# A change to a kernel

A Trainium2 kernel in raw Bass. Each change is traced through the code before it is run; then its result is given, and at the end why.

## The inputs

From the reference program:

~~~python
kernel_name = 'mk_flamingo_gated_d1_seqx_r4_957b65'
~~~

The reference program's inputs, by name, type and shape:

~~~text
x: float32 [4, 512, 512]
ctx_2048: float32 [4, 1601, 512]
g_xattn: float32 [1]
g_ffn: float32 [1]
L0_xattn_q_w: float32 [512, 512]
L0_xattn_q_b: float32 [512]
L0_xattn_k_w: float32 [512, 512]
L0_xattn_k_b: float32 [512]
L0_xattn_v_w: float32 [512, 512]
L0_xattn_v_b: float32 [512]
L0_xattn_k_img_w: float32 [512, 512]
L0_xattn_k_img_b: float32 [512]
L0_xattn_v_img_w: float32 [512, 512]
L0_xattn_v_img_b: float32 [512]
L0_xattn_o_w: float32 [512, 512]
L0_xattn_o_b: float32 [512]
L0_xattn_norm_q_w: float32 [512]
L0_xattn_norm_k_w: float32 [512]
L0_xattn_norm_k_img_w: float32 [512]
L0_ffn_w_gate: float32 [512, 8]
L0_ffn_w_gate_up: float32 [8, 512, 512]
L0_ffn_w_down: float32 [8, 256, 512]
L0_ffn_w_sh_gate_up: float32 [512, 2048]
L0_ffn_w_sh_down: float32 [1024, 512]
~~~

## The kernel

This version passes the check below. Parts that the changes do not touch are left out, as marked.

~~~python
import numpy as np
from contextlib import ExitStack
import concourse.bass as bass
from concourse import mybir
F32 = mybir.dt.float32
F32R = mybir.dt.float32r
U32 = mybir.dt.uint32
ACT = mybir.ActivationFunctionType
ALU = mybir.AluOpType
AX = mybir.AxisListType
NB = 4
D = 512
LQ = 512
# ... lines 14 to 20 left out
NE = 8
NG = 4 * NB
NT = 4 * NB
CAP = NB * LQ
NBLK = 2 * CAP // 256 + NE - 1
# ... lines 26 to 31 left out
def program(nc, ap, ctx):
    pe, dve, act, pool, sp = nc.tensor, nc.vector, nc.scalar, nc.gpsimd, nc.sync
    def sem(name):
        return ctx.enter_context(nc.semaphore(name))
    def sb(stack, name, shape, dt):
        return stack.enter_context(nc.sbuf_tensor(name, shape, dt))
    def mm3(out, ah, al, bh, bl, first, last):
        pe.matmul(out, ah, bh, start=first, stop=False)
        pe.matmul(out, ah, bl, start=False, stop=False)
        return pe.matmul(out, al, bh, start=False, stop=last)
    ps = ctx.enter_context(nc.psum_tensor("ps", [128, 8, 512], F32))
    KHd = nc.dram_tensor("KHd", (D, NCOL), F32).ap()
    KLd = nc.dram_tensor("KLd", (D, NCOL), F32).ap()
# ... lines 45 to 47 left out
    Xg = nc.dram_tensor("Xg", (NE * CAP, D), F32).ap()
# ... lines 49 to 51 left out
    ident = sb(ctx, "ident", [128, 128], F32)
    acc = sb(ctx, "acc", [128, NT, D], F32)
    tg = sb(ctx, "tg", [128, 2], F32)
    gin = sb(ctx, "gin", [128, 2], F32)
    st3 = sb(ctx, "st3", [128, NT, 12], F32)
    Kst = [sb(ctx, "Kst0", [128, 4, NKP], F32R)]
    Qst = [sb(ctx, "Qst0", [128, 4, LQ], F32R)]
# ... lines 59 to 61 left out
    p12 = ExitStack()
# ... lines 63 to 92 left out
    p_ra, d_ra = sem("p_ra"), sem("d_ra")
    d_mx, a_mh = sem("d_mx"), sem("a_mh")
    d_add = sem("d_add")
    p_sc, a_exp = sem("p_sc"), sem("a_exp")
    p_pv, p_tot = sem("p_pv"), sem("p_tot")
# ... lines 98 to 100 left out
    a_txt, d_oi, d_img, g_oi, d_inv = sem("a_txt"), sem("d_oi"), sem("d_img"), sem("g_oi"), sem("d_inv")
    a_ath, g_atl = sem("a_ath"), sem("g_atl")
    d_st3 = sem("d_st3")
    d_last = sem("d_last")
    s_den = sem("s_den")
    d_rs, a_rs = sem("d_rs"), sem("a_rs")
    s_gu = sem("s_gu")
    a_early, d_early = sem("a_early"), sem("d_early")
    s_zero = sem("s_zero")
    p_xt, a_xt, d_xt, d_xn3 = sem("p_xt"), sem("a_xt"), sem("d_xt"), sem("d_xn3")
# ... lines 111 to 117 left out
    s_scat = [sem(f"s_scat{i}") for i in range(NB)]
# ... lines 119 to 137 left out
    LAG = 3
# ... lines 139 to 177 left out
    Vg = [sb(p2, "Vg0", [128, NKT, 128], F32)]
    ones = sb(p2, "ones", [128, 32], F32)
    P = [sb(p2, f"P{i}", [128, 4, LQ], F32) for i in range(4)]
# ... lines 181 to 189 left out
    rt2 = sb(p2, "rt", [128, 2, D], F32)
    ot2 = sb(p2, "ot", [128, 2, D], F32)
# ... lines 192 to 240 left out
    def load_keys(G, part, rows=(0, 1, 2), first=0, last=1280):
        s, t0, i0 = G % 2, TEXT_AT[G // 4], IMAGE_AT[G // 4]
        pieces = [(first, last, t0 + first)] if part == 0 else [(1280, NTXT, t0 + 1280), (NTXT, NK, i0), (NK, NKP, i0 + NIMG - 1)]
        for r in rows:
            p0, d = 32 * r, (KHd, KHd, KLd)[r]
# ... lines 246 to 249 left out
        for p0, d in ((0, QHd), (32, QLd), (64, QHd)):
# ... lines 251 to 355 left out
    def pe_transposed(src, rows, n):
# ... lines 357 to 360 left out
        for g in range(4):
            ins = pe.transpose(ps[:, bank, 128 * g:128 * g + rows], src[:, 128 * g:128 * g + 128], ident[:rows, :rows])
# ... lines 363 to 368 left out
    def pe_mrow(bank):
        for qt in range(4):
            ins = pe.transpose(ps[0:8, bank, 128 * qt:128 * qt + 128], mx[:, qt].rearrange("p k j -> p (k j)"), ident[:])
        ins.then_inc(p_ra, 1)
    def pe_project():
# ... lines 374 to 376 left out
        def project(item, rows, ah, al, wh, wl):
# ... lines 378 to 380 left out
            for kk in range(4):
# ... lines 382 to 384 left out
                ins = mm3(ps[:rows, 2 + m % 4, :], ah[:, kk, :], al[:, kk, :], wh[:, kk, :], wl[:, kk, :], kk == 0, kk == 3)
# ... lines 386 to 396 left out
        ra = 0
        def units(i, part):
            nonlocal ra
            first, last = units_behind(i - LAG - 1), units_behind(i - LAG)
# ... lines 401 to 554 left out
    def dve_project():
# ... lines 556 to 628 left out
        def units(i, part):
            first, last = units_behind(i - LAG - 1), units_behind(i - LAG)
# ... lines 631 to 689 left out
    def pool_project():
# ... lines 691 to 694 left out
        def chunk_low(n):
# ... lines 696 to 699 left out
            pool.tensor_tensor(cl[:, n % 3, :, 0:c1 - c0], craw[:, n % 3, :, 0:c1 - c0], ch[:, n % 2, :, 0:c1 - c0].bitcast(F32), ALU.subtract).then_inc(g_cl, 1)
# ... lines 701 to 716 left out
    pe_project()
    act_project()
# ... lines 719 to 727 stand in the diff
    UNITS = (7, 6, 4, 6, 5, 6, 6, 5, 6, 5, 6, 2, 0)
    PLAN = [[1] * n + [0] * (7 - n) for n in UNITS]
    def exp_no(G, kt, j):
        return 52 * G + 4 * kt + j + 1
    def pv_no(G, kt):
        return 14 * G + (kt + 1 if kt < 10 else kt + 2)
# ... lines 734 to 739 stand in the diff
    def a_high(G):
        return aTh[:, G % 4, :] if G < 12 else Qst[1 if G < 14 else 2][:, 2 * (G % 2), :]
    def a_low(G):
        return aTl[:, G % 4, :] if G < 12 else Qst[1 if G < 14 else 2][:, 2 * (G % 2) + 1, :]
    def slot(G, kt):
        return (NKT * G + kt) % 4
# ... lines 746 to 749 left out
    def sp_attend():
# ... lines 751 to 754 left out
        for step in range(NSTEP):
# ... lines 756 to 774 left out
            if 1 <= G < NG:
                rt = rt2[:, pG % 2, :]
# ... lines 777 to 785 left out
                if kt == 7:
                    sp.wait_ge(s_den, 112 * pG + 48)
                    for j in range(4):
                        sp.dma_start(rt[32 * j:32 * j + 32, :], Rd[j].partition_broadcast(32)).then_inc(s_den, 16)
            if kt == 5 and G + 2 < NG:
                sp.wait_ge(p_sc, exp_no(G, 4, 3))
                load_keys(G + 2, 0, last=640)
            if kt == 10 and G + 2 < NG:
                sp.wait_ge(p_sc, exp_no(G, 9, 3))
                load_keys(G + 2, 0, first=640)
            if kt == 12 and G + 2 < NG:
                sp.wait_ge(p_sc, exp_no(G, 12, 3))
# ... lines 798 to 800 left out
    def pe_heads(bank, w, pt, p0, p1_, first, last):
        for j in range(4):
            ins = pe.matmul(ps[32 * j:32 * j + 32, bank, :], w(j), pt[p0:p1_, j, :], start=first, stop=last, tile_position=(p0, 32 * j))
        return ins
    def pe_project_tile(b, t, bank):
        for kk in range(4):
# ... lines 807 to 812 stand in the diff
        def ra_bank():
            if ra >= 68:
                pe.wait_ge(d_ra, ra - 2)
            return BANKS_RA[(ra - 65) % 3]
        def units(G, m, n):
            nonlocal ra
            for i in range(m, m + n):
# ... lines 820 to 825 left out
                pe_max_unit(G, i, ra, ra_bank())
                ra += 1
        def score(G, kt, j):
            s, m = G % 2, 128 if kt < 12 else 65
            e = exp_no(G, kt, j)
# ... lines 831 to 840 left out
            if e > 3:
                pe.wait_ge(a_exp, e - 3)
            pe.matmul(ps[:m, 2 + (e - 1) % 3, :], Kst[s][0:100, j, 128 * kt:128 * kt + m], Qst[G % 3][0:100, j, :],
                      start=True, stop=True).then_inc(p_sc, 1)
        def weigh(G, kt, p0, p1_, first, last):
# ... lines 846 to 851 left out
                    pe.wait_ge(a_tr, NTR)
                    pe.wait_ge(d_tr, NTR)
# ... lines 854 to 860 stand in the diff
        def both_halves_of_10(G):
            pt = P[slot(G, 10)]
            pe.wait_ge(a_txt, 2 * G + 1)
            pe.wait_ge(d_img, 2 * G) if G else pe.wait_ge(d_ones, 1)
            for j in range(4):
                tot = pe.matmul(ps[32 * j:32 * j + 32, 7, :], ones[0:64, :], pt[0:64, j, :],
# ... lines 867 to 869 left out
            tot.then_inc(p_tot, 1)
            pv.then_inc(p_pv, 1)
        def image(G):
            weigh(G, 11, 0, 128, False, False)
            weigh(G, 12, 0, 65, False, True)
# ... lines 875 to 881 stand in the diff
        for step in range(NSTEP):
            G, kt = divmod(step, NKT)
# ... lines 884 to 914 left out
            if kt == 12:
                both_halves_of_10(G)
                if more:
                    pe.wait_ge(d_mx, G + 2)
                    pe.wait_ge(d_ra, ra)
                    pe_mrow(BANKS_RA[(ra - 65) % 3])
                    ra += 1
# ... lines 922 to 928 left out
            if G in PROJECTED and kt in (4, 6, 8, 10):
                b = PROJECTED[G]
                if kt == 4:
                    pe.wait_ge(a_ath, 4 * b + 4)
                    pe.wait_ge(g_atl, 4 * b + 4)
                    if b == 0:
# ... lines 935 to 949 stand in the diff
            m = 128 if kt < 12 else 65
            if j == 0 and NKT * G + kt >= 4:
                fG, fk = divmod(NKT * G + kt - 4, NKT)
                act.wait_ge(p_pv, pv_no(fG, fk))
                if fG == NG - 1 and fk < 10:
                    act.wait_ge(d_add, 4 * fG + max(1, fk))
                elif fk < 8:
                    act.wait_ge(g_sum, sum_no(fG, fk))
                elif fk < 10:
                    act.wait_ge(d_add, 4 * fG + (2 if fk == 8 else 4))
                else:
                    act.wait_ge(p_tot, tot_no(fG, fk))
            if j == 2 and kt == 11 and G < NG - 1:
                act.wait_ge(d_add, 4 * G + 1)
            e = exp_no(G, kt, j)
            act.wait_ge(p_sc, e)
            act.activation(P[slot(G, kt)][:m, j, :], ps[:m, 2 + (e - 1) % 3, :], ACT.Exp, scale=SCALE).then_inc(a_exp, 1)
        def txt_weighed(G):
            act.wait_ge(p_pv, pv_no(G, 9) + 1)
            if G >= 2:
                act.wait_ge(g_oi, 2 * (G - 1))
            act.activation(ot2[:, G % 2, :], ps[:, 6, :], ACT.Copy).then_inc(a_txt, 1)
        def txt_total(G):
            act.wait_ge(p_tot, 5 * G + TEXT_TOTAL)
            act.activation(rt2[:, G % 2, :], ps[:, 7, :], ACT.Copy).then_inc(a_txt, 1)
        def split(G):
# ... lines 976 to 980 left out
            if G >= 12:
                act.wait_ge(p_sc, exp_no(13 if G < 14 else 14, 12, 3))
            act.activation(a_high(G), oi[:], ACT.Copy).then_inc(a_ath, 1)
        for step in range(NSTEP):
# ... lines 985 to 991 stand in the diff
                    exps(G, kt, j)
                    if kt == 11 and j == 1:
                        txt_weighed(G)
                    if kt == 12 and j == 1 and G + 1 < NG:
                        act_rows_high(G + 1, BANKS_RA[(rows_ra(G + 1) - 65) % 3])
# ... lines 997 to 1000 left out
            if step in (3, 5, 7, 9):
                k = (step - 3) // 2
                act.wait_ge(s_wo, 16)
                act.activation(Woh[:, k], wo[:, k], ACT.Copy).then_inc(a_woh, 1)
            for i in range(3):
                if step == LASTG + 4 + 3 * i:
                    hi = guh[0][:, 2 * i:2 * i + 2] if i < 2 else dnh[0]
                    act.wait_ge(s_gu, 32 * (i + 1))
                    act.activation(hi, early, ACT.Copy).then_inc(a_early, 1)
# ... lines 1010 to 1019 stand in the diff
        dve.wait_ge(p_ra, ra + 1)
        dve.scalar_tensor_tensor(acc[:, k, :], ps[:, bank, :], tg[:, 0:1], acc[:, k, :], ALU.mult, ALU.add).then_inc(d_ra, 1)
        dve.wait_ge(d_ra, ra + 1)
        dve.bn_stats(st3[:, k, 0:6], acc[:, k, :]).then_inc(d_st3, 1)
        dve.wait_ge(d_st3, 2 * k + 1)
        dve.bn_aggr(st3[:, k, 6:8], st3[:, k, 0:6]).then_inc(d_st3, 1)
    def variance(b):
        v = st3[:, 4 * b:4 * b + 4, :]
        dve.wait_ge(d_st3, 2 * (4 * b + 4))
        dve.tensor_scalar(v[:, :, 8], v[:, :, 7], 1e-5, None, ALU.add).then_inc(d_rs, 1)
    def inverse_root(b):
# ... lines 1031 to 1036 stand in the diff
        ra = 65
        def units(G, m, n):
            nonlocal ra
            for i in range(m, m + n):
                dve_max_unit(i, ra, BANKS_RA[(ra - 65) % 3])
                ra += 1
        def add_half_of_7(G):
            dve.wait_ge(a_exp, exp_no(G, 7, 3))
            dve.wait_ge(g_sum, sum_no(G, 6))
            dve.tensor_tensor(sacc[:, 2:4], sacc[:, 2:4], P[slot(G, 7)][:, 2:4], ALU.add).then_inc(d_add, 1)
        def sum_of_last(kt):
            G = NG - 1
            dve.wait_ge(a_exp, exp_no(G, kt, 3))
            if kt == 1:
                dve.wait_ge(p_tot, 5 * (G - 1) + TEXT_TOTAL)
            else:
                dve.wait_ge(d_add, 4 * G + kt - 1)
            dve.tensor_tensor(sacc[:], (P[slot(G, 0)] if kt == 1 else sacc)[:], P[slot(G, kt)][:], ALU.add).then_inc(d_add, 1)
        def add_to_sum(G, kt, h):
            dve.wait_ge(a_exp, exp_no(G, kt, 3))
# ... lines 1057 to 1060 left out
        for step in range(NSTEP):
# ... lines 1062 to 1094 left out
            elif kt == 11:
# ... lines 1096 to 1099 left out
                add_to_sum(G, 8, slice(0, 4))
            elif kt == 12:
                add_to_sum(G, 9, slice(0, 2))
                if more:
                    dve_rows_low(G + 1, BANKS_RA[(ra - 65) % 3])
                    ra += 1
                add_to_sum(G, 9, slice(2, 4))
            else:
                units(G + 1, at, sum(plan))
            if G in PROJECTED and kt in (4, 6, 8, 10):
                dve_project_tile(PROJECTED[G], (kt - 4) // 2, ra, BANKS_RA[(ra - 65) % 3])
                ra += 1
            for i in range(3):
                if step == LASTG + 4 + 3 * i:
                    hi, lo = (guh[0][:, 2 * i:2 * i + 2], gul[0][:, 2 * i:2 * i + 2]) if i < 2 else (dnh[0], dnl[0])
                    dve.wait_ge(a_early, i + 1)
                    dve.tensor_tensor(lo, early, hi.bitcast(F32), ALU.subtract).then_inc(d_early, 1)
            if step == NKT * NG:
                for b in range(NB - 1):
# ... lines 1119 to 1154 stand in the diff
            pool.wait_ge(a_exp, exp_no(G, kt, 3))
            if kt == 1:
                if G:
                    pool.wait_ge(p_tot, 5 * (G - 1) + TEXT_TOTAL)
            else:
                pool.wait_ge(g_sum, sum_no(G, kt) - 1)
            h = slice(0, 2 if kt == 7 else 4)
            pool.tensor_tensor(sacc[:, h], (P[slot(G, 0)] if kt == 1 else sacc)[:, h], P[slot(G, kt)][:, h], ALU.add).then_inc(g_sum, 1)
        def normalise(G):
            ot, rt = ot2[:, G % 2, :], rt2[:, G % 2, :]
# ... lines 1165 to 1167 left out
            pool.tensor_tensor(oi[:], oi[:], ot, ALU.add).then_inc(g_oi, 1)
            pool.wait_ge(g_oi, 2 * G + 1)
            pool.wait_ge(s_den, 112 * (G + 1))
            pool.tensor_tensor(oi[:], oi[:], rt, ALU.mult).then_inc(g_oi, 1)
        def split(G):
            pool.wait_ge(a_ath, G + 1)
            if G in (4, 8):
                pool.wait_ge(p_ra, rows_ra(G + 2) + 1)
            if G >= 12:
                pool.wait_ge(p_sc, exp_no(13 if G < 14 else 14, 12, 3))
            pool.tensor_tensor(a_low(G), oi[:], a_high(G).bitcast(F32), ALU.subtract).then_inc(g_atl, 1)
        for step in range(NSTEP):
# ... lines 1180 to 1184 left out
            if step == 12:
                pool.wait_ge(a_woh, 4)
                pool.wait_ge(d_add, 4)
                for k in range(4):
                    pool.tensor_tensor(Wol[:, k], wo[:, k], Woh[:, k].bitcast(F32), ALU.subtract).then_inc(g_wol, 1)
# ... lines 1190 to 1192 left out
                    split(G - 1)
    sp_attend()
    pe_attend()
# ... lines 1196 to 1263 stand in the diff
    def tb_of(z):
        return z % 2 + 2 * (z // 8)
    def set_of(z):
# ... lines 1267 to 1284 left out
        if q < TAIL:
            return p_y, 2 * (q - 4) + 2
        return p_dn, 32 + 8 * (q - TAIL) + 8
# ... lines 1288 to 1302 stand in the diff
        gu_routed = ap["w_gate_up"].rearrange("e (k p) f -> p e k f", p=128)
        dn_routed = ap["w_down"].rearrange("e (k p) h -> p e k h", p=128)
        xg_blocks = Xg.rearrange("(n t p) d -> p n t d", t=2, p=128)
        def load_gu(q):
# ... lines 1307 to 1310 left out
            if 4 <= q < TAIL:
                e = sp.value_load(row_e[0:1, q - 4:q - 3], min_val=0, max_val=NE - 1)
                sp.dma_start(gur[s][:], gu_routed[:, bass.ds(e, 1)].rearrange("p e k f -> p (e k) f")).then_inc(s_gur[s], 16)
            else:
                y = q if q < 4 else q - TAIL
                for h in range(2):
                    sp.dma_start(gur[s][:, :, 256 * h:256 * h + 256], gu_shared[:, :, h, 256 * y:256 * y + 256]).then_inc(s_gur[s], 16)
# ... lines 1318 to 1342 left out
        for tb in range(NB):
# ... lines 1344 to 1349 left out
        for i in range(NBLK):
            load_gu(i + 6)
            if i + 2 < NBLK:
# ... lines 1353 to 1362 left out
        for k in range(NT):
            sp.wait_ge(d_ga, 2 * k + 2)
            if k >= 8:
                sp.wait_ge(d_acc, 4 * (14 + k // 4 - 2) + k % 4 + 1)
# ... lines 1367 to 1387 stand in the diff
            if z == 8:
                if f == 0:
                    pe.wait_ge(a_xh, NTILE)
# ... lines 1391 to 1393 left out
            elif z:
                pe.wait_ge(d_af if half else a_sg, 2 * (z - 1) + f + 1)
            for kk in range(4):
                ins = mm3(ps[:, i, :], guh[w][:, kk, c0:c0 + 128], gul[w][:, kk, c0:c0 + 128],
                          xTh[tb][:, kk, :], xTl[tb][:, kk, :], kk == 0, kk == 3)
            ins.then_inc(p_up, 1)
        def down(z):
# ... lines 1401 to 1407 left out
            for t in range(4):
# ... lines 1409 to 1413 left out
                for kk in range(2):
                    ins = mm3(ps[:, 4 + use % 2, :], ah[s][:, kk, 128 * t:128 * t + 128], al[s][:, kk, 128 * t:128 * t + 128],
                              dnh[w][:, kk, :], dnl[w][:, kk, :], kk == 0, kk == 1)
                ins.then_inc(p_dn, 1)
        def route(tb):
# ... lines 1419 to 1425 left out
            for kk in range(4):
                ins = mm3(ps[0:NE, 7, :], gth[:, kk, :], gtl[:, kk, :], xTh[tb][:, kk, :], xTl[tb][:, kk, :], kk == 0, kk == 3)
            ins.then_inc(p_rt, 1)
        def logits_across(tb):
            pe.wait_ge(d_lr, tb + 1)
            for t in range(4):
                ins = pe.transpose(ps[:, 7, NE * t:NE * t + NE], lrow[:, 128 * t:128 * t + 128], ident[0:NE, 0:NE])
            ins.then_inc(p_lg, 1)
        def prefix(tb):
# ... lines 1435 to 1437 left out
            ins = pe.matmul(ps[:, 7, 64:96], ONES, run[:, 4 * tb:4 * tb + 4, :].rearrange("p k e -> p (k e)"), start=False, stop=True)
            if tb == 3:
                ins = pe.matmul(ps[:, 7, 128:136], ONES, run[:, NT, :], start=True, stop=True)
            ins.then_inc(p_pf, 1)
        def rows_across(j):
# ... lines 1443 to 1450 left out
            for g in range(4):
                ins = pe.transpose(ps[:, j % 2, 128 * g:128 * g + 128], xg[i % 2][:, j % 2, 128 * g:128 * g + 128], ident[:])
            ins.then_inc(p_x, 1)
        def rows_gate_up(j):
# ... lines 1455 to 1464 left out
            for kk in range(4):
                ins = mm3(ps[:, 2 + j % 2, :], xh[:, j % 2, kk, :], xl[:, j % 2, kk, :], guh[q % 2][:, kk, :], gul[q % 2][:, kk, :], kk == 0, kk == 3)
            ins.then_inc(p_g, 1)
        def product_across(j):
# ... lines 1469 to 1472 left out
            for g in range(2):
                ins = pe.transpose(ps[:, 6 + j % 2, 128 * g:128 * g + 128], fr[:, j % 2, 128 * g:128 * g + 128], ident[:])
            ins.then_inc(p_a, 1)
        def rows_down(j):
# ... lines 1477 to 1483 left out
                pe.wait_ge(d_y, j - 1)
            pe.wait_ge(a_th, j + 1)
            pe.wait_ge(d_tl, j + 1)
# ... lines 1487 to 1501 stand in the diff
                            route(tb)
                        elif i == 1:
                            logits_across(tb)
                        elif i == 3:
# ... lines 1506 to 1519 left out
        for z in range(8, 16):
            for f in range(2):
                for half in range(2):
                    gate_or_up(z, f, half)
                    if z == 8:
                        if f == 0 and half == 0:
                            product_across(NTILE - 1)
                        elif f == 0:
                            rows_down(NTILE - 2)
                        elif half:
# ... lines 1530 to 1533 left out
    def act_ffn():
        act.wait_ge(d_rs, 8)
        act.wait_ge(g_atl, 15)
        def gu_high(q):
# ... lines 1538 to 1540 left out
            act.activation(guh[q % 2], gur[raw_slot(q)][:], ACT.Copy).then_inc(a_gu, 1)
        def dn_high(q):
            act.wait_ge(s_dnr[raw_slot(q)], 16 * raw_loads(q))
# ... lines 1544 to 1553 stand in the diff
            if z:
                act.wait_ge(d_af, 2 * z + f - 1)
            act.activation(sg[:, f, :], ps[:, 2 * f, :], ACT.Silu).then_inc(a_sg, 1)
# ... lines 1557 to 1559 left out
            act.activation(ah[s][:, f, :], af[:, f, :], ACT.Copy).then_inc(a_ah, 1)
        def rows_high(j):
# ... lines 1562 to 1564 left out
            act.activation(xh[:, j % 2], ps[:, j % 2, :].rearrange("p (g s) -> p g s", g=4), ACT.Copy).then_inc(a_xh, 1)
        def rows_silu(j):
# ... lines 1567 to 1569 left out
            act.activation(sr[:, j % 2, :], ps[:, 2 + j % 2, 0:256], ACT.Silu).then_inc(a_s, 1)
        def product_high(j):
            act.wait_ge(p_a, j + 1)
# ... lines 1573 to 1587 stand in the diff
            elif z < 7:
                dn_high(z // 2 + 1)
        rows_high(0)
        for j in range(NTILE):
# ... lines 1592 to 1601 left out
            if j == 7:
                act.wait_ge(d_wt, 1)
                act.activation(wt[:, :, 1], wt[:, :, 0], ACT.Exp).then_inc(a_we, 1)
# ... lines 1605 to 1614 left out
                else:
                    dn_high(q + 1)
# ... lines 1617 to 1633 stand in the diff
            dve.wait_ge(a_sg, 2 * z + f + 1)
            if z:
                dve.wait_ge(d_al, 2 * z + f - 1)
            dve.tensor_tensor(af[:, f, :], sg[:, f, :], ps[:, 2 * f + 1, :], ALU.mult).then_inc(d_af, 1)
            dve.wait_ge(a_ah, 2 * z + f + 1)
            dve.tensor_sub(al[s][:, f, :], af[:, f, :], ah[s][:, f, :].bitcast(F32)).then_inc(d_al, 1)
        def down(z):
            for t in range(4):
# ... lines 1642 to 1645 left out
                else:
                    dve.wait_ge(d_xn3, k + 1)
# ... lines 1648 to 1650 left out
                dve.scalar_tensor_tensor(acc[:, k, :], ps[:, 4 + use % 2, :], tg[:, 1:2], acc[:, k, :], ALU.mult, ALU.add).then_inc(d_acc, 1)
# ... lines 1652 to 1693 left out
        def table():
            count, blocks, first = tab[:, 0, 0:NE], tab[:, 1, 0:NE], tab[:, 2, 0:NE]
# ... lines 1696 to 1749 left out
        def rows_product(j):
# ... lines 1751 to 1753 left out
            dve.tensor_tensor(fr[:, j % 2, :], sr[:, j % 2, :], ps[:, 2 + j % 2, 256:512], ALU.mult).then_inc(d_m, 1)
        def product_low(j):
            dve.wait_ge(a_th, j + 1)
            dve.tensor_sub(tl[:, j % 2], ps[:, 6 + j % 2, 0:256].rearrange("p (g s) -> p g s", g=2), th[:, j % 2].bitcast(F32)).then_inc(d_tl, 1)
        def rows_out(j):
# ... lines 1759 to 1761 left out
            dve.tensor_copy(yr[:, j % 2, :], ps[:, 4 + j % 2, :]).then_inc(d_y, 1)
        def add_gathered(r):
            for g in range(gathered(r - 1), gathered(r)):
# ... lines 1765 to 1769 left out
                    dve.wait_ge(d_ga, g)
                z = 6 + k // 4 if k < 8 else max([x for x in range(8, 8 + r) if tb_of(x) == k // 4], default=None)
# ... lines 1772 to 1781 stand in the diff
        for z in range(8):
            if z in (2, 3):
                normed(4 * z)
                normed(4 * z + 1)
            for f in range(2):
                for half in range(2):
                    i = 2 * f + half
                    if z in ROUTE_STEP and i < 2:
                        tb = ROUTE_STEP.index(z)
# ... lines 1791 to 1797 stand in the diff
            if z == 7:
                rows_low(0)
# ... lines 1800 to 1830 left out
    def pool_ffn():
        pool.wait_ge(d_rs, 8)
        def gu_low(q):
            pool.wait_ge(a_gu, q)
            pool.tensor_tensor(gul[q % 2], gur[raw_slot(q)][:], guh[q % 2].bitcast(F32), ALU.subtract).then_inc(g_gu, 1)
        def dn_low(q):
            pool.wait_ge(a_dn, q)
            pool.tensor_tensor(dnl[q % 2], dnr[raw_slot(q)][:], dnh[q % 2].bitcast(F32), ALU.subtract).then_inc(g_dn, 1)
        def scatter(tb):
            if tb == 0:
                pool.wait_ge(s_zero, 16 * NG)
# ... lines 1842 to 1848 stand in the diff
                for i in range(2):
                    pool.wait_ge(s_y[i], 16 * NBLK)
# ... lines 1851 to 1853 left out
            pool.indirect_dma_start(gat[:, g % 4, :], None, Yg, bass.IndirectOffsetOnAxis(ypos[:, k, s:s + 1], 0)).then_inc(s_gat[g % 4], 16)
# ... lines 1855 to 1865 left out
        for i in range(NBLK):
# ... lines 1867 to 1886 left out
def kernel(**inputs):
# ... lines 1888 to 1896 left out
    cst = np.zeros((128, 384), np.float32)
# ... lines 1898 to 1916 left out
    ins, ap = {}, {}
# ... lines 1918 to 1925 left out
~~~

## The check

Each version is built for the chip and then run in the instruction-level simulator with its race detector on. The run must end, and the outputs must be finite and agree with the reference within bounds. A version can fail by a data race, a semaphore race, a deadlock, NaN or inf, wrong values, a read of memory that it has not written, or a refusal by the build. The simulator fills memory that was never written with NaN and refuses most reads of bytes that still belong to an earlier tile. The race detector takes semaphore waits and drains, with what follows from them, as order. Queue order serves between TensorE's matmuls and transposes, except in the row-tile case below; on another engine it does not order a compute instruction's write after an earlier compute instruction's read, whatever the distance. It also counts as data races, when nothing orders them, two engines on one PSUM bank and 32-partition quadrant, reads included; two matmuls from different row tiles of one tiling mode into one bank and quadrant; and two Pool instructions in which different Q7 cores both read or both write the same 16 partitions, the cores being counted from each operand's start partition. A wait on an engine's compute instruction covers its earlier compute instructions. Most reads of SBUF or PSUM bytes last written under another tensor's name are refused, padding included.

## Change 1, to the kernel above

~~~diff
--- before.py
+++ after.py
@@ -719,9 +719,82 @@
     dve_project()
     pool_project()
     p1.close()
+    p12.close()
     guh, gul = [in_kst0(0, 4, 512)], [in_kst0(2048, 4, 512)]
     dnh, dnl = [in_kst0(4096, 2, 512)], [in_kst0(5120, 2, 512)]
     early = Vg[0][:, 0:8, :].rearrange("p a b -> p (a b)").rearrange("p (k n) -> p k n", k=2)
+    p3 = ExitStack()
+    guh.append(sb(p3, "guh1", [128, 4, 512], F32R)[:])
+    gul.append(sb(p3, "gul1", [128, 4, 512], F32R)[:])
+    dnh.append(sb(p3, "dnh1", [128, 2, 512], F32R)[:])
+    dnl.append(sb(p3, "dnl1", [128, 2, 512], F32R)[:])
+    gur = [sb(p3, "gur0", [128, 4, 512], F32)]
+    dnr = [sb(p3, "dnr0", [128, 2, 512], F32)]
+    ah = [Qst[0][:, 0:2, :], Qst[0][:, 2:4, :]]
+    al = [sb(p3, f"al{i}", [128, 2, 512], F32R) for i in range(2)]
+    sg = sb(p3, "sg", [128, 2, 512], F32)
+    af = sb(p3, "af", [128, 2, 512], F32)
+    gtr = sb(p3, "gtr", [128, 4, NE], F32)
+    gth = sb(p3, "gth", [128, 4, NE], F32R)
+    gtl = sb(p3, "gtl", [128, 4, NE], F32R)
+    cst = sb(p3, "cst", [128, 384], F32)
+    lg = sb(p3, "lg", [128, NT, NE], F32)
+    lm = sb(p3, "lm", [128, NT, NE], F32)
+    li = sb(p3, "li", [128, NT, NE], U32)
+    ixf = sb(p3, "ixf", [128, NT, 2], F32)
+    hot = sb(p3, "hot", [128, 4, 2, NE], F32)
+    both = sb(p3, "both", [128, 4, NE], F32)
+    run = sb(p3, "run", [128, NT + 1, NE], F32)
+    rank = sb(p3, "rank", [128, 4, NE], F32)
+    posf = sb(p3, "posf", [128, NT, 2], F32)
+    pos = sb(p3, "pos", [128, NT, 2], U32)
+    ypos = sb(p3, "ypos", [128, NT, 2], U32)
+    shift = sb(p3, "shift", [128, NE], F32)
+    wt = sb(p3, "wt", [128, NT, 6], F32)
+    tab = sb(p3, "tab", [128, 6, NBLK], F32)
+    tabw = sb(p3, "tabw", [128, NBLK, NE], F32)
+    row_e = sb(p3, "row_e", [1, NBLK], U32)
+    row_r = sb(p3, "row_r", [1, NBLK], U32)
+    xTh23 = sb(p3, "xTh23", [128, 2, 4, 512], F32R)
+    xTl23 = sb(p3, "xTl23", [128, 2, 4, 512], F32R)
+    UPPER, ONES = cst[:, 0:128], cst[:, 128:256]
+    IOTA, EBASE, STEPS = cst[:, 256:264], cst[:, 264:272], cst[:, 272:280]
+    BELOW = cst[:, 280:344].rearrange("p (e f) -> p e f", e=NE)
+    BLOCK = cst[:, 344:344 + NBLK]
+    p3a = ExitStack()
+    sb(p3a, "gap", [128, 8], F32)
+    xnA = sb(p3a, "xnA", [128, 4, D], F32)
+    xTh0 = sb(p3a, "xTh0", [128, 4, 512], F32R)
+    xTl0 = sb(p3a, "xTl0", [128, 4, 512], F32R)
+    xnB = sb(p3a, "xnB", [128, 4, D], F32)
+    xTh1 = sb(p3a, "xTh1", [128, 4, 512], F32R)
+    xTl1 = sb(p3a, "xTl1", [128, 4, 512], F32R)
+    lrow = sb(p3a, "lrow", [NE, 512], F32)
+    xTh = [xTh0[:], xTh1[:], xTh23[:, 0], xTh23[:, 1]]
+    xTl = [xTl0[:], xTl1[:], xTl23[:, 0], xTl23[:, 1]]
+    p3a.close()
+    p3b = ExitStack()
+    sb(p3b, "gap2", [128, 8], F32)
+    gur.append(sb(p3b, "gur1", [128, 4, 512], F32))
+    xg1 = sb(p3b, "xg1", [128, 2, D], F32)
+    xh = sb(p3b, "xh", [128, 2, 4, 128], F32R)
+    xl = sb(p3b, "xl", [128, 2, 4, 128], F32R)
+    sr = sb(p3b, "sr", [128, 2, 256], F32)
+    fr = sb(p3b, "fr", [128, 2, 256], F32)
+    dnr.append(sb(p3b, "dnr1", [128, 2, 512], F32))
+    xg = [sb(p3b, "xg0", [128, 2, D], F32), xg1]
+    th = sb(p3b, "th", [128, 2, 2, 128], F32R)
+    tl = sb(p3b, "tl", [128, 2, 2, 128], F32R)
+    yr = sb(p3b, "yr", [128, 2, D], F32)
+    hots = sb(p3b, "hots", [128, 2 * NT, NE], F32)
+    yposf = sb(p3b, "yposf", [128, 2 * NT], F32)
+    gat = sb(p3b, "gat", [128, 4, D], F32)
+    def across_bank(k):
+        return (4, 2, 3, 4, 4, 5, 6, 4)[k] if k < 8 else 6
+    def across_before(k):
+        return (None, None, None, 0, 3, None, None, 4)[k] if k < 8 else (6 if k == 8 else k - 1)
+    def xn_at(k):
+        return (xnA, xnB)[k // 4 % 2][:, k % 4, :]
     BANKS_RA = (0, 1, 5)
     NSTEP = NKT * NG + 2
     LASTG = NKT * (NG - 1)
@@ -734,6 +807,8 @@
     def tot_no(G, kt):
         return 5 * G + {10: 3, 11: 4, 12: 5}[kt]
     TEXT_TOTAL, IMAGE_TOTAL = 2, 5
+    LAST_IMAGE = 5
+    TAIL_BANKS = (0, 1, 0, 1)
     def sum_no(G, kt):
         return 7 * G + max(1, kt)
     PROJECTED = {5: 0, 9: 1, 15: 2}
@@ -807,6 +882,16 @@
             ins = mm3(ps[:, bank, :], a_high(4 * b + kk)[:, 128 * t:128 * t + 128], a_low(4 * b + kk)[:, 128 * t:128 * t + 128],
                       Woh[:, kk, :], Wol[:, kk, :], kk == 0, kk == 3)
         ins.then_inc(p_ra, 1)
+    def pe_across(k):
+        pe.wait_ge(d_xn3, k + 1)
+        if across_before(k) is not None:
+            pe.wait_ge(a_xt, across_before(k) + 1)
+            pe.wait_ge(d_xt, across_before(k) + 1)
+        elif k in (5, 6):
+            pe.wait_ge(d_last, 24)
+        for g in range(4):
+            ins = pe.transpose(ps[:, across_bank(k), 128 * g:128 * g + 128], xn_at(k)[:, 128 * g:128 * g + 128], ident[:])
+        ins.then_inc(p_xt, 1)
     def pe_attend():
         pe.wait_ge(d_mm, NMM)
         ra = 65
@@ -854,7 +939,7 @@
             pe.wait_ge(a_exp, exp_no(G, kt, 3))
             pe_heads(6, lambda j: Vg[s][p0:p1_, kt, 32 * j:32 * j + 32], P[slot(G, kt)], p0, p1_, first, last).then_inc(p_pv, 1)
         def total(G, kt, p0, p1_, first, last):
-            pe_heads(7, lambda j: ones[p0:p1_, :], P[slot(G, kt)], p0, p1_, first, last).then_inc(p_tot, 1)
+            pe_heads(7 if G < NG - 1 else LAST_IMAGE, lambda j: ones[p0:p1_, :], P[slot(G, kt)], p0, p1_, first, last).then_inc(p_tot, 1)
         def text_end(G):
             weigh(G, 9, 0, 128, False, False)
             weigh(G, 10, 0, 64, False, True)
@@ -875,7 +960,10 @@
             pe.wait_ge(d_add, 4 * G + (4 if G < NG - 1 else 9))
             pe_heads(7, lambda j: ones[:, :], sacc, 0, 128, False, True).then_inc(p_tot, 1)
         def image_total(G):
-            pe.wait_ge(a_txt, 2 * G + 2)
+            if G < NG - 1:
+                pe.wait_ge(a_txt, 2 * G + 2)
+            else:
+                pe.wait_ge(d_ra, ra)
             total(G, 10, 64, 128, True, False)
             total(G, 11, 0, 128, False, False)
             total(G, 12, 0, 65, False, True)
@@ -935,15 +1023,30 @@
                         pe.wait_ge(g_wol, 4)
                 pe_project_tile(b, (kt - 4) // 2, ra_bank())
                 ra += 1
-        for t in range(4):
+        def project_last(t):
+            nonlocal ra
             pe.wait_ge(a_ath, NG + t)
             pe.wait_ge(d_last, 4 * t + 12)
-            pe_project_tile(NB - 1, t, ra_bank())
+            pe.wait_ge(d_ra, ra - min(t, 1))
+            pe_project_tile(NB - 1, t, TAIL_BANKS[t])
             ra += 1
+        pe.wait_ge(a_exp, exp_no(NG - 1, 12, 3))
+        project_last(0)
+        project_last(1)
+        pe_across(0)
+        pe_across(1)
+        project_last(2)
+        pe_across(2)
+        project_last(3)
+        pe_across(3)
     def root_of_variance_act(b):
         v = st3[:, 4 * b:4 * b + 4, :]
         act.wait_ge(d_rs, b + 1 if b < NB - 1 else 7)
         act.activation(v[:, :, 9], v[:, :, 8], ACT.Sqrt).then_inc(a_rs, 1)
+    def act_across(k):
+        act.wait_ge(p_xt, k + 1)
+        v = ps[:, across_bank(k), :].rearrange("p (g s) -> p g s", g=4)
+        act.activation(xTh[k // 4][:, :, 128 * (k % 4):128 * (k % 4) + 128], v, ACT.Copy).then_inc(a_xt, 1)
     def act_attend():
         act.wait_ge(p_mm, NMM)
         def exps(G, kt, j):
@@ -985,7 +1088,7 @@
             G, kt = divmod(step, NKT)
             if kt == 1 and 2 <= G < NG:
                 split(G - 2)
-            if kt == 0 and G:
+            if kt == 0 and 0 < G < NG:
                 txt_total(G - 1)
             for j in range(4):
                 if G < NG:
@@ -1010,10 +1113,17 @@
             if step == NKT * NG:
                 for b in range(NB - 1):
                     root_of_variance_act(b)
-        for t in range(4):
+        def split_last(t):
             cs = slice(128 * t, 128 * t + 128)
             act.wait_ge(d_last, 4 * t + 11)
             act.activation(a_high(NG - 1)[:, cs], oi[:, cs], ACT.Copy).then_inc(a_ath, 1)
+        for t in range(3):
+            split_last(t)
+        act_across(0)
+        act_across(1)
+        split_last(3)
+        act_across(2)
+        act_across(3)
         root_of_variance_act(NB - 1)
     def dve_project_tile(b, t, ra, bank):
         k = 4 * b + t
@@ -1031,6 +1141,15 @@
         v = st3[:, 4 * b:4 * b + 4, :]
         dve.wait_ge(a_rs, b + 1)
         dve.reciprocal(v[:, :, 10], v[:, :, 9]).then_inc(d_rs, 1)
+    def normed(k):
+        if k >= 8:
+            dve.wait_ge(s_scat[(k - 8) // 4], 128)
+        dve.tensor_scalar(xn_at(k), acc[:, k, :], st3[:, k, 6:7], st3[:, k, 10:11], ALU.subtract, ALU.mult).then_inc(d_xn3, 1)
+    def dve_across(k):
+        dve.wait_ge(a_xt, k + 1)
+        v = ps[:, across_bank(k), :].rearrange("p (g s) -> p g s", g=4)
+        cs = slice(128 * (k % 4), 128 * (k % 4) + 128)
+        dve.tensor_sub(xTl[k // 4][:, :, cs], v, xTh[k // 4][:, :, cs].bitcast(F32)).then_inc(d_xt, 1)
     def dve_attend():
         dve.wait_ge(d_ob, NT)
         dve.memset(ones[:], 1.0).then_inc(d_ones, 1)
@@ -1119,36 +1238,51 @@
                     variance(b)
         G = NG - 1
         rt, ot = rt2[:, G % 2, :], ot2[:, G % 2, :]
-        dve.wait_ge(a_txt, 2 * G + 2)
-        for t in range(4):
+        def results_of_last(t):
             cs = slice(128 * t, 128 * t + 128)
-            dve.reciprocal(rt[:, cs], rt[:, cs]).then_inc(d_last, 1)
-        dve.wait_ge(d_last, 4)
-        for t in range(4):
-            cs = slice(128 * t, 128 * t + 128)
-            dve.tensor_tensor(ot[:, cs], ot[:, cs], rt[:, cs], ALU.mult).then_inc(d_last, 1)
-        for b in range(NB - 1):
-            inverse_root(b)
-        dve.wait_ge(d_last, 8)
-        dve.wait_ge(p_pv, pv_no(G, 12))
-        dve.wait_ge(p_tot, 5 * G + IMAGE_TOTAL)
-        dve.wait_ge(g_atl, G)
-        dve.wait_ge(a_ath, G)
-        for t in range(4):
-            cs = slice(128 * t, 128 * t + 128)
-            dve.reciprocal(rt[:, cs], ps[:, 7, cs]).then_inc(d_last, 1)
+            dve.reciprocal(rt[:, cs], ps[:, LAST_IMAGE, cs]).then_inc(d_last, 1)
             dve.wait_ge(d_last, 4 * t + 9)
             dve.tensor_tensor(oi[:, cs], ps[:, 6, cs], rt[:, cs], ALU.mult).then_inc(d_last, 1)
             dve.wait_ge(d_last, 4 * t + 10)
             dve.tensor_tensor(oi[:, cs], oi[:, cs], ot[:, cs], ALU.add).then_inc(d_last, 1)
             dve.wait_ge(a_ath, NG + t)
             dve.tensor_tensor(a_low(NG - 1)[:, cs], oi[:, cs], a_high(NG - 1)[:, cs].bitcast(F32), ALU.subtract).then_inc(d_last, 1)
-            if t:
-                dve_project_tile(NB - 1, t - 1, ra, BANKS_RA[(ra - 65) % 3])
-                ra += 1
-        dve_project_tile(NB - 1, 3, ra, BANKS_RA[(ra - 65) % 3])
+        def project_last(t):
+            dve_project_tile(NB - 1, t, ra + t, TAIL_BANKS[t])
+        dve.wait_ge(a_txt, 2 * G + 1)
+        dve.wait_ge(p_tot, 5 * G + TEXT_TOTAL)
+        for t in range(4):
+            cs = slice(128 * t, 128 * t + 128)
+            dve.reciprocal(rt[:, cs], ps[:, 7, cs]).then_inc(d_last, 1)
+        dve.wait_ge(d_last, 4)
+        for t in range(4):
+            cs = slice(128 * t, 128 * t + 128)
+            dve.tensor_tensor(ot[:, cs], ot[:, cs], rt[:, cs], ALU.mult).then_inc(d_last, 1)
+        dve.wait_ge(d_last, 8)
+        dve.wait_ge(p_pv, pv_no(G, 12))
+        dve.wait_ge(p_tot, 5 * G + IMAGE_TOTAL)
+        dve.wait_ge(g_atl, G)
+        dve.wait_ge(a_ath, G)
+        results_of_last(0)
+        results_of_last(1)
+        for b in range(NB - 1):
+            inverse_root(b)
+        dve.wait_ge(d_rs, 6)
+        for k in range(4):
+            normed(k)
+        project_last(0)
+        results_of_last(2)
+        project_last(1)
+        results_of_last(3)
+        for k in range(3):
+            dve_across(k)
+        project_last(2)
+        dve_across(3)
+        project_last(3)
         variance(NB - 1)
         inverse_root(NB - 1)
+        normed(4)
+        normed(5)
     def pool_attend():
         all_projected(pool)
         def add(G, kt):
@@ -1196,68 +1330,6 @@
     act_attend()
     dve_attend()
     pool_attend()
-    p12.close()
-    p3 = ExitStack()
-    guh.append(sb(p3, "guh1", [128, 4, 512], F32R)[:])
-    gul.append(sb(p3, "gul1", [128, 4, 512], F32R)[:])
-    dnh.append(sb(p3, "dnh1", [128, 2, 512], F32R)[:])
-    dnl.append(sb(p3, "dnl1", [128, 2, 512], F32R)[:])
-    gur = [sb(p3, "gur0", [128, 4, 512], F32)]
-    dnr = [sb(p3, "dnr0", [128, 2, 512], F32)]
-    ah = [Qst[0][:, 0:2, :], Qst[0][:, 2:4, :]]
-    al = [sb(p3, f"al{i}", [128, 2, 512], F32R) for i in range(2)]
-    sg = sb(p3, "sg", [128, 2, 512], F32)
-    af = sb(p3, "af", [128, 2, 512], F32)
-    gtr = sb(p3, "gtr", [128, 4, NE], F32)
-    gth = sb(p3, "gth", [128, 4, NE], F32R)
-    gtl = sb(p3, "gtl", [128, 4, NE], F32R)
-    cst = sb(p3, "cst", [128, 384], F32)
-    lg = sb(p3, "lg", [128, NT, NE], F32)
-    lm = sb(p3, "lm", [128, NT, NE], F32)
-    li = sb(p3, "li", [128, NT, NE], U32)
-    ixf = sb(p3, "ixf", [128, NT, 2], F32)
-    hot = sb(p3, "hot", [128, 4, 2, NE], F32)
-    both = sb(p3, "both", [128, 4, NE], F32)
-    run = sb(p3, "run", [128, NT + 1, NE], F32)
-    rank = sb(p3, "rank", [128, 4, NE], F32)
-    posf = sb(p3, "posf", [128, NT, 2], F32)
-    pos = sb(p3, "pos", [128, NT, 2], U32)
-    ypos = sb(p3, "ypos", [128, NT, 2], U32)
-    shift = sb(p3, "shift", [128, NE], F32)
-    wt = sb(p3, "wt", [128, NT, 6], F32)
-    tab = sb(p3, "tab", [128, 6, NBLK], F32)
-    tabw = sb(p3, "tabw", [128, NBLK, NE], F32)
-    row_e = sb(p3, "row_e", [1, NBLK], U32)
-    row_r = sb(p3, "row_r", [1, NBLK], U32)
-    xTh23 = sb(p3, "xTh23", [128, 2, 4, 512], F32R)
-    xTl23 = sb(p3, "xTl23", [128, 2, 4, 512], F32R)
-    UPPER, ONES = cst[:, 0:128], cst[:, 128:256]
-    IOTA, EBASE, STEPS = cst[:, 256:264], cst[:, 264:272], cst[:, 272:280]
-    BELOW = cst[:, 280:344].rearrange("p (e f) -> p e f", e=NE)
-    BLOCK = cst[:, 344:344 + NBLK]
-    p3a = ExitStack()
-    xn3 = sb(p3a, "xn3", [128, 8, D], F32)
-    lrow = sb(p3a, "lrow", [NE, 512], F32)
-    xTh01 = sb(p3a, "xTh01", [128, 2, 4, 512], F32R)
-    xTl01 = sb(p3a, "xTl01", [128, 2, 4, 512], F32R)
-    xTh = [xTh01[:, 0], xTh01[:, 1], xTh23[:, 0], xTh23[:, 1]]
-    xTl = [xTl01[:, 0], xTl01[:, 1], xTl23[:, 0], xTl23[:, 1]]
-    p3a.close()
-    p3b = ExitStack()
-    gur.append(sb(p3b, "gur1", [128, 4, 512], F32))
-    dnr.append(sb(p3b, "dnr1", [128, 2, 512], F32))
-    xg = [sb(p3b, "xg0", [128, 2, D], F32)]
-    sr = sb(p3b, "sr", [128, 2, 256], F32)
-    xg.append(sb(p3b, "xg1", [128, 2, D], F32))
-    xh = sb(p3b, "xh", [128, 2, 4, 128], F32R)
-    xl = sb(p3b, "xl", [128, 2, 4, 128], F32R)
-    fr = sb(p3b, "fr", [128, 2, 256], F32)
-    th = sb(p3b, "th", [128, 2, 2, 128], F32R)
-    tl = sb(p3b, "tl", [128, 2, 2, 128], F32R)
-    yr = sb(p3b, "yr", [128, 2, D], F32)
-    hots = sb(p3b, "hots", [128, 2 * NT, NE], F32)
-    yposf = sb(p3b, "yposf", [128, 2 * NT], F32)
-    gat = sb(p3b, "gat", [128, 4, D], F32)
     NTILE = 2 * NBLK
     NSET = 8 + NBLK
     TAIL = 4 + NBLK
@@ -1288,15 +1360,11 @@
     ACROSS = {(0, 0): (4,), (0, 1): (5, 6), (0, 2): (7,), (2, 0): (8,), (2, 1): (9,), (2, 2): (10,), (2, 3): (11,),
               (3, 0): (12,), (3, 1): (13,), (3, 2): (14,), (3, 3): (15,)}
     ROUTE_STEP = (0, 1, 4, 5)
-    def across_bank(k):
-        return (6, 4, 5)[k % 3] if k < 8 else 6
-    def across_before(k):
-        return k - 3 if k < 8 else (6 if k == 8 else k - 1)
     def gathered(r):
         return min(2 * NT, 5 * r)
     def sp_ffn():
-        sp.wait_ge(d_rs, 8)
-        sp.wait_ge(g_atl, 15)
+        sp.wait_ge(p_tot, 5 * (NG - 1) + IMAGE_TOTAL)
+        sp.wait_ge(p_pv, pv_no(NG - 1, 12))
         sp.dma_start(cst[:], ap["cst"]).then_inc(s_c3, 16)
         sp.dma_start(gtr[:], ap["w_gate"].rearrange("(k p) n -> p k n", p=128)).then_inc(s_c3, 16)
         gu_shared = ap["w_sh_gate_up"].rearrange("(k p) (h f) -> p k h f", p=128, h=2)
@@ -1367,21 +1435,15 @@
             sp.dma_start(ap["out"].rearrange("b (t p) d -> p (b t) d", p=128)[:, k, :], acc[:, k, :]).then_inc(s_out, 16)
         sp.wait_ge(s_out, 16 * NT)
     def pe_ffn():
-        pe.wait_ge(d_rs, 8)
-        def across(k):
-            pe.wait_ge(d_xn3, k + 1)
-            if across_before(k) >= 0:
-                pe.wait_ge(a_xt, across_before(k) + 1)
-                pe.wait_ge(d_xt, across_before(k) + 1)
-            for g in range(4):
-                ins = pe.transpose(ps[:, across_bank(k), 128 * g:128 * g + 128], xn3[:, k % 8, 128 * g:128 * g + 128], ident[:])
-            ins.then_inc(p_xt, 1)
+        LAST_RA = 65 * NG + 8 + 4
         def gate_or_up(z, f, half):
             tb, q = tb_of(z), set_of(z)
             w, c0, i = q % 2, 256 * half + 128 * f, 2 * f + half
             if z % 2 == 0 and i == 0:
                 pe.wait_ge(a_early, 3) if q == 0 else pe.wait_ge(a_gu, q)
                 pe.wait_ge(d_early, 3) if q == 0 else pe.wait_ge(g_gu, q)
+            if z == 0 and i < 2:
+                pe.wait_ge(d_ra, LAST_RA + 3 + i)
             if z < 2 and i == 0:
                 pe.wait_ge(a_xt, 4 * tb + 4)
                 pe.wait_ge(d_xt, 4 * tb + 4)
@@ -1487,15 +1549,13 @@
             for kk in range(2):
                 ins = mm3(ps[:, 4 + j % 2, :], th[:, j % 2, kk, :], tl[:, j % 2, kk, :], dnh[q % 2][:, kk, :], dnl[q % 2][:, kk, :], kk == 0, kk == 1)
             ins.then_inc(p_y, 1)
-        for k in range(4):
-            across(k)
         for z in range(8):
             for f in range(2):
                 for half in range(2):
                     i = 2 * f + half
                     gate_or_up(z, f, half)
                     for k in ACROSS.get((z, i), ()):
-                        across(k)
+                        pe_across(k)
                     if z in ROUTE_STEP:
                         tb = ROUTE_STEP.index(z)
                         if i == 0:
@@ -1544,10 +1604,6 @@
             if q >= 2:
                 act.wait_ge(*dn_used(q - 2))
             act.activation(dnh[q % 2], dnr[raw_slot(q)][:], ACT.Copy).then_inc(a_dn, 1)
-        def across(k):
-            act.wait_ge(p_xt, k + 1)
-            v = ps[:, across_bank(k), :].rearrange("p (g s) -> p g s", g=4)
-            act.activation(xTh[k // 4][:, :, 128 * (k % 4):128 * (k % 4) + 128], v, ACT.Copy).then_inc(a_xt, 1)
         def products(z, f):
             s = z % 2
             act.wait_ge(p_up, 4 * z + 2 * f + 1)
@@ -1573,15 +1629,13 @@
             if j >= 2:
                 act.wait_ge(p_y, j - 1)
             act.activation(th[:, j % 2], ps[:, 6 + j % 2, 0:256].rearrange("p (g s) -> p g s", g=2), ACT.Copy).then_inc(a_th, 1)
-        for k in range(4):
-            across(k)
         act.wait_ge(s_c3, 32)
         act.activation(gth[:], gtr[:], ACT.Copy).then_inc(a_gt, 1)
         for z in range(8):
             for f in range(2):
                 for half in range(2):
                     for k in ACROSS.get((z, 2 * f + half), ()):
-                        across(k)
+                        act_across(k)
                 products(z, f)
             if z % 2 == 0:
                 gu_high(z // 2 + 1)
@@ -1617,17 +1671,6 @@
     def dve_ffn():
         dve.wait_ge(d_rs, 8)
         dve.wait_ge(g_atl, 15)
-        def normed(k):
-            if k >= 8:
-                dve.wait_ge(s_scat[(k - 8) // 4], 128)
-            dve.tensor_scalar(xn3[:, k % 8, :], acc[:, k, :], st3[:, k, 6:7], st3[:, k, 10:11], ALU.subtract, ALU.mult).then_inc(d_xn3, 1)
-        def across(k):
-            if k + 2 < 8 or k in (8, 9, 12, 13):
-                normed(k + 2)
-            dve.wait_ge(a_xt, k + 1)
-            v = ps[:, across_bank(k), :].rearrange("p (g s) -> p g s", g=4)
-            cs = slice(128 * (k % 4), 128 * (k % 4) + 128)
-            dve.tensor_sub(xTl[k // 4][:, :, cs], v, xTh[k // 4][:, :, cs].bitcast(F32)).then_inc(d_xt, 1)
         def products(z, f):
             s = z % 2
             dve.wait_ge(p_up, 4 * z + 2 * f + 2)
@@ -1772,10 +1815,6 @@
                 if z is not None:
                     dve.wait_ge(d_acc, 4 * z + k % 4 + 1)
                 dve.scalar_tensor_tensor(acc[:, k, :], gat[:, g % 4, :], wt[:, k, 4 + g % 2:5 + g % 2], acc[:, k, :], ALU.mult, ALU.add).then_inc(d_ga, 1)
-        normed(0)
-        normed(1)
-        for k in range(4):
-            across(k)
         dve.wait_ge(a_gt, 1)
         dve.tensor_sub(gtl[:], gtr[:], gth[:].bitcast(F32)).then_inc(d_gt, 1)
         dve.memset(run[:, 0, :], 0.0).then_inc(d_run, 1)
@@ -1791,7 +1830,9 @@
                         if i == 0:
                             route(tb)
                     for k in ACROSS.get((z, i), ()):
-                        across(k)
+                        if k in (4, 5, 8, 9, 12, 13):
+                            normed(k + 2)
+                        dve_across(k)
                 products(z, f)
                 if f == 0 and z in ROUTE_STEP:
                     choose(ROUTE_STEP.index(z))
@@ -1842,7 +1883,7 @@
             pool.wait_ge(d_pos, 4 * tb + 4)
             for k in range(4 * tb, 4 * tb + 4):
                 for s in range(2):
-                    pool.indirect_dma_start(Xg, bass.IndirectOffsetOnAxis(pos[:, k, s:s + 1], 0), xn3[:, k % 8, :], None).then_inc(s_scat[tb], 16)
+                    pool.indirect_dma_start(Xg, bass.IndirectOffsetOnAxis(pos[:, k, s:s + 1], 0), xn_at(k), None).then_inc(s_scat[tb], 16)
         def gather(g):
             if g == 0:
                 pool.wait_ge(d_ypos, 4)
~~~

### Trace

1. The diff in order:
   - `p12.close()` and every p3, p3a and p3b allocation move ahead of the attend phase. `xn3` becomes `xnA`/`xnB`, `xTh01`/`xTl01` become four tensors, `gap`/`gap2` are added and p3b is reordered.
   - `across_bank`, `across_before` and `xn_at` become shared.
   - `LAST_IMAGE = 5` and `TAIL_BANKS` are new.
   - `pe_across`, `act_across`, `dve_across` and `normed` become shared.
   - Group 15's image total goes to bank 5.
   - ACT's `txt_total(15)` is dropped.
   - The tails of PE, ACT and DVE interleave the last projection with across 0..3.
   - SP's ffn waits become `p_tot` and `p_pv`. `pe.wait_ge(d_rs, 8)` goes, and `gate_or_up` gets `d_ra` waits.
   - The scatter reads `xn_at(k)`.

2. The dropped `txt_total(15)`. Does any wait still need a_txt 32? Each G gives 2G+1 from `txt_weighed` and 2G+2 from `txt_total`; G=15 now ends at 31. `image_total` takes the other branch for 15, and DVE waits `2 * G + 1` = 31. In the printed SP code `1 <= G < NG` keeps pG at 14 or less. No printed wait asks for 32.

3. DVE now reads the text total from `ps[:, 7, cs]` after p_tot 5*15+2 = 77, which is the sacc matmul. Later totals of group 15 go to bank 5, so bank 7 is not written again until `route(0)`. That follows PE's wait on d_ra 1055, which covers the earlier DVE reads. The write to `rt2[:, 1]` comes after Pool's use for G=13: `txt_weighed(15)` waited g_oi 28, which is `normalise(13)`'s second increment, and DVE waits that a_txt. The chain is complete.

4. Bank 5 is one of `BANKS_RA` (0, 1, 5). Can an earlier use be unread when `total(15, 10, ...)` starts? `pe.wait_ge(d_ra, ra)` requires every earlier ra item to have been consumed. ACT's high copies of rows precede DVE's lows of them. The first image matmul has start True. Bank 6 still holds the image product, begun after `pe.wait_ge(a_txt, 2 * G + 1)`. Row-tile shapes are as in bank 7, the calls 64:128, then 0:128, then 0:65; only the first is a half-height tile, so no two row tiles of one mode meet there.

5. The ra total. The sum of UNITS is 64, plus one rows item makes 65 per group; 65 already stand at the start, 15 further groups give 1040, and PROJECTED adds 12. R = 1052 = 65*16+8+4 = `LAST_RA`. For `project_last`, t=0 uses bank 0 and waits d_ra R; t=1 uses bank 1 with ra=R+1 and waits R; t=2 uses bank 0 with ra=R+2 and waits R+1, meaning tile 0 was read; t=3 uses bank 1 and waits R+2. In ffn, bank 0 waits R+3 and bank 1 waits R+4. Those are exactly the last readers.

6. d_last: four text reciprocals, then four products, give 8. Tile t gives 4t+9, 4t+10, 4t+11 and 4t+12. ACT's `split_last(t)` waits 4t+11, PE waits 4t+12, and the top is 24, which `pe_across(5)` and `(6)` wait for. a_ath is 15 after splits 0..14, and `split_last(t)` makes 16+t = `NG + t`. Same-engine reads of rt and oi have their d_last waits, except the last subtraction's read of oi, which DVE's wait on a_ath `NG + t` orders through ACT's 4t+11.

7. Could the interleaving deadlock?
   - DVE: results 0 and 1 need a_ath 17, which ACT gives before any across. Roots 0..2 were issued earlier. Then `normed` 0..3 follow, and project 0 needs p_ra R+1.
   - PE: projects 0 and 1, then across 0 and 1, need d_xn3 2. Project 2 needs a_ath 18, d_last 20 and d_ra R+1.
   - ACT: split 2 waits d_last 19, then across 0 and 1, then split 3 on d_last 23.
   - DVE: project 1, results 3 and across 0..2, which need a_xt 3.
   - PE: across(2) needs d_xn3 3. Project 3 needs d_ra R+2, given by DVE's project 1. across(3) needs a_xt 1 and d_xt 1.
   
   DVE's project 2 and across(3) follow, then project 3, variance (d_rs 7), ACT's root and the inverse (d_rs 8). Every wait points to an instruction already reachable.

8. Across banks. k=0,1,2 use 4, 2, 3, the score banks; PE waited a_exp 832 = 780+48+4 first. k=3 waits for 0, k=4 for 3, k=7 for 4, k=8 for 6, and k=9 on for k-1, all on both a_xt and d_xt. Does `gate_or_up(0, 1, ...)` in banks 2 and 3 meet across 1 or 2? The i==0 wait for a_xt 4 and d_xt 4 precedes it. By the Trainium skill's PSUM page, two engines in one bank and quadrant collide, reads included; DVE's subtraction waits a_xt, so it follows ACT's read.

9. `normed` order is 0..3, 4, 5, then 6 and 7 at k=4 and 5, then 8 and 9 at z=2, 10 and 11, 12 and 13 at z=3, 14 and 15. d_xn3 therefore counts k+1. The second use of xnA waits `s_scat[0]` at 128, eight DMAs of 16; the PE read of it came before DVE's own d_xt work through a_xt.

10. p3b over p3a, both after a 32-byte gap:
    - gur1 (8 KiB) covers xnA.
    - xg1+xh cover xTh0.
    - xl+sr+fr cover xTl0.
    - dnr1+xg0 cover xnB.
    - th+tl+yr cover xTh1.
    - `hots`, `yposf` and `gat` cover `xTl1` and part of `lrow`.
    
    xnA and xnB meet the same successors as the two halves of xn3 did. tb 0 is last read at z=6, so xl, written at z==7, is later. th, tl and yr come after `product_across`, past z=7. hots moved from old tb 0 bytes onto tb 1's, read until z=7. DVE's products at z=7, f=1 wait p_up 32, so a write after them is ordered. The lines writing hots are left out.

11. Early p3 writes over p12 or p2 bytes: xnA, xTh0 and xTl0 while Woh, Wol, oi, ot2, rt2, Qst[1] and Qst[2] are live, and SP's cst and gtr after p_tot 80. For P, sacc, Vg and ones those waits cover PE's last readers; DVE waited p_pv, p_tot, g_atl and a_ath before writing xnA. Addresses of oi, Woh and the rest, and the load guards, are left out, so overlap with live tensors cannot be formed. The gap tensors and the split of xn3 fit a placement fitted around them, but do not prove it.

12. Operands: ACT and DVE read PSUM and write SBUF; each DVE op has at most one PSUM tensor. Pool touches no PSUM here. The new names are bound before use, and the `nonlocal ra` is present.

13. Weighing: every printed count, bank and wait closes. The riskiest new access in print is image total 15 in bank 5, closed by `pe.wait_ge(d_ra, ra)`. The remaining risk is a race over early-written p3 bytes in unseen addresses. The forecast is a pass.

Verdict before the run: it passes the check (chance of passing: 73 in 100).

### Result

The version failed with a data race.

~~~text
RaceCondition: Single-core race (core 0)
WRITE(gur0) without proper synchronization with prior op READ(Vg0) which is DVE instruction #1705, but this WRITE is only synchronized with DVE instructions through #1702. The current op is SDMA packets on HWDGE queue of SP (qSPDynamicHW) engines 0,1,2,3,4,5,6,7,8,9,10,11,12,13,14,15 (#705 on engine 0).
Prior Instruction I-15806 : DVE TensorTensor wait:S[a_early]>=3 out=[dt.float32r@Kst0_set+5120:[[6408, 128], [1, 1024]]] in=[dt.float32@Vg0_set:[[1664, 128], [1, 1024]], dt.float32@Kst0_set+4096:[[6408, 128], [1, 1024]]] op=AluOpType.subtract  update:S[d_early]++1
Current Instruction I-16380 :  SP DMACopy out=[dt.float32@gur0_set:[[2048, 128], [512, 4], [1, 256]]] in=[dt.float32@in_w_sh_gate_up_set+256:[[2048, 128], [262144, 4], [1, 256]]] queue=qSPDynamicHW mode=Copy oob_is_err=True cce_op=AluOpType.bypass single_packet=False ant_dge_precooked=True  update:S[s_gur0]+=16
~~~

## Trying a fix

The current op is an SP DMA writing `gur0`. The prior op is DVE #1705, which reads `Vg0` on `a_early` 3 and raises `d_early`; the write is ordered only after DVE #1702. `early` is a view of `Vg0`. At `step == LASTG + 4 + 3 * i` with i=2, DVE subtracts `dnh[0]` from it, giving `d_early` 3. The change replaced SP's waits for `d_rs` 8 and `g_atl` 15 by `p_tot` 80 and `pv_no(NG - 1, 12)`. The old `d_rs` 8 came after every `early` read; the new pair covers PE's readers but not this subtraction. Step 11 counted only PE's readers of `Vg0`. A repair is for SP to wait for `d_early` 3. That also covers ACT's `early` copies, because the subtraction waits `a_early` 3. Placed before the first ffn DMA, it guards every load over `Vg0` and keeps the earlier start.

~~~diff
--- before.py
+++ after.py
@@ -1366,4 +1366,5 @@
         sp.wait_ge(p_tot, 5 * (NG - 1) + IMAGE_TOTAL)
         sp.wait_ge(p_pv, pv_no(NG - 1, 12))
+        sp.wait_ge(d_early, 3)
         sp.dma_start(cst[:], ap["cst"]).then_inc(s_c3, 16)
         sp.dma_start(gtr[:], ap["w_gate"].rearrange("(k p) n -> p k n", p=128)).then_inc(s_c3, 16)
~~~

`d_early` reaches exactly 3 in the attend phase, from DVE work that needs no ffn load, so the wait cannot deadlock and orders #1705 before the `gur0` write. The declared sizes put `dnr0`, `gtr` and `cst` inside the old `P` tensors, whose readers the kept waits cover. No count or space changes. What remains is a second race that this one hid, where ACT or DVE writes `xTh0`, `xTl0` or `xnA` early over bytes at addresses not printed. A pass is likelier than not. Chance of passing: 77 in 100.

The patched version passed the check.

The pass confirms that the missing order was on the splits of `early`; the patched version was not run on a chip. The wait cures the fault. `cst` and `gtr` now wait too, though the `Vg0` readers do not concern them; a wait just before the first `gur` or `dnr` load, whichever comes first, would also serve. The forecast's "`dnr0`, `gtr` and `cst` inside the old `P` tensors" is too sure for `dnr0`: by the declared sizes it could still start in `Vg0` or `ones`.

## Why change 1 failed

The check decides: between engines only semaphore waits and drains, with what follows from them, give order. In the passing kernel `sp.wait_ge(d_rs, 8)` gave it, since the last `inverse_root` comes after every split on DVE. The Trainium skill's architecture page calls unsynchronised access to the same memory a real hazard, so a chip could get wrong `dnl[0]`; whether timing would hit it was not tried.

The trace in hindsight. Step 11 stopped too early at "For P, sacc, Vg and ones those waits cover PE's last readers": PE is not the last reader of `Vg`. Step 1 named SP's new waits, but no step asked what SP's old `d_rs` 8 had covered. Step 11's list of early SP writes, `cst` and `gtr`, also leaves out `gur0`.

Step 5 had found R = 1052. PE's `image_total` waits for that `d_ra` count before it raises `p_tot` to 80. Following the count into `dve_project_tile`, where `bn_stats` and `bn_aggr` come after the increment, and on to the split of `early` after that call, would have shown how far SP's order reached on DVE.

In step 13, "every printed count, bank and wait closes" is false, because the missing order is in print. Its choice of image total 15 as the riskiest new access in print is wrong as well: the earlier SP loads were riskier. Its remaining risk, a race over early-written p3 bytes, is the one that struck; that `gur0` and `Vg0` share bytes is confirmed only by the message. The counts in steps 5 and 6 hold on recounting.

To carry over. When a change replaces a late wait before DMAs into reused SBUF with earlier ones, list every reader and writer of the old buffer, views and other engines included. Then check that the new waits, with what follows from them, reach the last such compute instruction on each engine and the completion of each such DMA, and not just an earlier instruction whose increment the chain passes through.
